# A change to a kernel

A Trainium2 kernel in raw Bass. Each change is traced through the code before it is run; then its result is given, and at the end why.

## The inputs

From the reference program:

~~~python
kernel_name = 'mk_early_fusion_d1_tok_img1024_r4_64d3b9'
~~~

The reference program's inputs, by name, type and shape:

~~~text
x: float32 [8, 512, 256, 4]
txt: float32 [8, 77, 256]
L0_tok_weight: float32 [256, 4]
L0_tok_weighted_sum: float32 [256, 256]
L0_attn_in_proj_weight: float32 [768, 256]
L0_attn_in_proj_bias: float32 [768]
L0_attn_logit_scale: float32 [16, 1, 1]
L0_attn_head_scale: float32 [16, 1, 1]
L0_attn_out_w: float32 [256, 256]
L0_attn_out_b: float32 [256]
L0_ffn_gamma1: float32 [256]
L0_ffn_Wq: float32 [256, 256]
L0_ffn_bq: float32 [256]
L0_ffn_Wdown: float32 [256, 64]
L0_ffn_bdown: float32 [64]
L0_ffn_Wup: float32 [64, 512]
L0_ffn_bup: float32 [512]
L0_ffn_Wo: float32 [256, 256]
L0_ffn_bo: float32 [256]
L0_ffn_gamma2: float32 [256]
L0_ffn_Wg: float32 [256, 8]
L0_ffn_bg: float32 [8]
L0_ffn_We: float32 [8, 256, 256]
~~~

## The kernel

This version passes the check below. Parts that the changes do not touch are left out, as marked.

~~~python
import concourse.bass as bass
from concourse import mybir
from contextlib import ExitStack
F32 = mybir.dt.float32
BF16 = mybir.dt.bfloat16
F16 = mybir.dt.float16
U32 = mybir.dt.uint32
I32 = mybir.dt.int32
ALU = mybir.AluOpType
ACT = mybir.ActivationFunctionType
AX = mybir.AxisListType
P = 128
B = 8
N_IMG, N_TXT = 512, 77
D = 256
KC = D // P
H, HD = 16, 16
FX = D * 4
XC = FX // P
IMG_TILES = N_IMG * B // P
TOKENS = (N_IMG + N_TXT) * B
TILES = -(-TOKENS // P)
TAIL = TOKENS - (TILES - 1) * P
LAT = 64
E = 8
BIG = float(2 ** 120)
RSQRT_MAGIC = 0x5F3759DF
LN_EPS, RMS_EPS = 1e-5, 1e-6
MEAN, RS, NM, RR = range(4)
XB = 6
XT = 3
MIX = 4
HEAD = range(TILES - 2, TILES + 1)
AHEAD = 4
WS = 256.0
NBIAS = 3 * D + D + D + D + E
BC = -(-NBIAS // P)
def wait(eng, sem, value):
    if not isinstance(value, int) or value > 0:
        eng.wait_ge(sem, value)
def settle(eng, sem):
    eng.wait_ge(sem, 1)
def tiles_in_order(eng, body, back, ahead, unroll=2, last_ahead=None, start=None, then=None):
    first = -(-(back + 1) // unroll) * unroll
    turns = (TILES - (last_ahead or ahead) - first) // unroll
    for i in range(-ahead if start is None else start, first):
        body(i, i % unroll)
    with eng.Fori(first // unroll, first // unroll + turns) as g:
        for p in range(unroll):
            body(g * unroll + p, p)
    for i in range(first + unroll * turns, TILES + back):
        body(i, i % unroll)
        if then:
            then(i)
def in_tail(head, i):
    if i in HEAD:
        turn = i - HEAD[-1] - 1
        head(turn, turn % 2)
def real(i, k):
    return not isinstance(i, int) or 0 <= i + k < TILES
def build(nc, x, txt, wst_in, w_rep, in_w, logit, head, out_w, g1, wq, wd, bd, wu, bu, bv, bo, bq,
          wo, g2, wg, we, biases, bscale_c, ident_c, amask_c, fmask_c, out):
    with ExitStack() as ctx, ExitStack() as phase1:
        def sb(name, shape, dt=F32, stack=ctx):
            return stack.enter_context(nc.sbuf_tensor(name, shape, dt))
        def halves(name, shape):
            return sb(name + "_h", shape, F16), sb(name + "_l", shape, F16)
        def sem(name):
            return ctx.enter_context(nc.semaphore(name))
# ... lines 70 to 72 left out
        inw_h, inw_l = halves("inw", [P, KC, 3 * D])
# ... lines 74 to 86 left out
        brow = sb("brow", [3, P * BC], BF16)
        ones3 = sb("ones3", [3, P], BF16)
        am = sb("am", [4, P + 512], BF16)
        fm = sb("fm", [2, P + 512], BF16)
# ... lines 91 to 97 left out
        vaug = [sb(f"vaug{p}", [P, H, HD + 1]) for p in range(3)]
        lat = sb("lat", [LAT + 1, P])
        lat_h, lat_l = halves("lat", [LAT + 1, P])
        qraw = sb("qraw", [P, D])
        qpad = sb("qpad", [P, H, 32])
        v48 = [sb(f"v48_{p}", [P, 16, 48]) for p in range(2)]
        def sb1(name, shape, dt=F32):
            return sb(name, shape, dt, phase1)
        def halves1(name, shape):
            return sb1(name + "_h", shape, F16), sb1(name + "_l", shape, F16)
        wst = sb1("wst", [P, 2, D])
        wrep = sb1("wrep", [P, 4, D])
        tokw = sb1("tokw", [P, XC, D])
# ... lines 111 to 129 left out
        xbuf = [sb1(f"xbuf{b}", [P, XC, P]) for b in range(XB)]
        x_t = [halves1(f"x_t{b}", [P, XC, P]) for b in range(XT)]
        st1 = sb1("st1", [P, TILES, 6])
        warm = sb1("warm", [P, 1])
        bv_s = sb1("bv_s", [P, KC])
        bank = [ctx.enter_context(nc.psum_tensor(f"bank{n}", [P, 512], F32)) for n in range(8)]
        def product(dst, a_h, a_l, b_h, b_l, chunks, start=True, stop=True):
            for c in range(chunks):
                nc.tensor.matmul(dst, a_h(c), b_h(c), start=start and c == 0, stop=False)
                nc.tensor.matmul(dst, a_h(c), b_l(c), start=False, stop=False)
                last = nc.tensor.matmul(dst, a_l(c), b_h(c), start=False, stop=stop and c == chunks - 1)
            return last
        def rows_times(dst, t_h, t_l, w_h, w_l, bias=None):
            last = product(dst, lambda c: t_h[:, c, :], lambda c: t_l[:, c, :], w_h, w_l, KC, stop=bias is None)
            if bias is not None:
                last = nc.tensor.matmul(dst, ones3[:, :], brow[:, bias], start=False, stop=True)
            return last
        wa_in, wf_in, we_in, b_in, tokw_in, c_in, txt_in, txt_zero = (
            sem(n) for n in ("wa_in", "wf_in", "we_in", "b_in", "tokw_in", "c_in", "txt_in", "txt_zero"))
        x_in = [sem(f"x_in{b}") for b in range(XB)]
# ... lines 150 to 159 left out
        def coefficients(pool, lo, hi):
# ... lines 161 to 167 left out
            nc.gpsimd.tensor_tensor(rs, rs, ln_eps[:, :].to_broadcast([P, hi - lo]), ALU.add)
            nc.gpsimd.tensor_scalar(nm, mean, -1.0, None, ALU.mult).then_inc(veps_ready, 1)
            pool.wait_ge(veps_ready, n)
            nc.gpsimd.tensor_tensor(rs, rs, neghalf[:, lo:hi], ALU.pow).then_inc(rs_ready, 1)
# ... lines 172 to 186 left out
        WU_AT, TXT_AT, BIAS_AT = 19, 5, 13
        with nc.Block() as block:
            @block.sync
            def _(sp):
                sp.dma_start(wst[:, :, :], wst_in).then_inc(tokw_in, 16)
                sp.dma_start(wrep[:, :, :], w_rep.unsqueeze(0).to_broadcast([P, 4 * D])).then_inc(tokw_in, 16)
                def tile(i):
                    if i >= XB:
                        sp.wait_ge(lo_ready, i - XB + 1)
                    sp.dma_start(xbuf[i % XB][:, :, :], x[i * P:(i + 1) * P, :]).then_inc(x_in[i % XB], 16)
                def load(sem_in, *items):
                    for dst, src in items:
                        sp.dma_start(dst, src).then_inc(sem_in, 16)
                for i in range(4):
                    tile(i)
                full = TILES - 1 - IMG_TILES
                sp.wait_ge(txt_zero, 1)
                load(txt_in, (h_all[:, IMG_TILES:TILES - 1, :], txt[0:full * P, :].rearrange("(n p) f -> p n f", p=P)),
                     (h_all[0:TAIL, TILES - 1, :], txt[full * P:full * P + TAIL, :]))
                for i in range(4, IMG_TILES):
                    tile(i)
                    if i == 5:
                        load(wa_in, (inw[:, :, :], in_w.rearrange("(c p) n -> p c n", p=P)),
                             (outw[:, :, :], out_w.rearrange("(c p) n -> p c n", p=P)), (headw[:, :], head))
                    if i == 7:
                        load(b_in, (bv_s[:, :], bv), (bo_s[:, :], bo.unsqueeze(0).to_broadcast([P, D])),
                             (bq_s[:, :], bq.unsqueeze(0).to_broadcast([P, D])), (bias_f[:, :], biases),
                             (bias_s[:, :], bscale_c), (ls[:, :], logit.unsqueeze(0).to_broadcast([P, H])))
                    if i == 9:
                        load(wf_in, (wq_s[:, :, :], wq.rearrange("(c p) n -> p c n", p=P)),
                             (wd_s[:, :, :], wd.rearrange("(c p) n -> p c n", p=P)), (wu_s[0:LAT, :], wu),
                             (wu_s[LAT:LAT + 1, :], bu.unsqueeze(0)), (g1_s[:, :], g1), (g2_s[:, :], g2))
                    if i == 10:
                        load(wf_in, (wo_s[:, :, :], wo.rearrange("(c p) n -> p c n", p=P)),
                             (wg_s[:, :, :], wg.rearrange("(c p) n -> p c n", p=P)), (bd_s[:, :], bd.unsqueeze(1)))
                    if i == 11:
                        load(c_in, (ident[:, :], ident_c), (am_f[:, :], amask_c), (fm_f[:, :], fmask_c))
                    if 12 <= i < 20 and i % 2 == 0:
                        c, k = (i - 12) // 4, (i - 12) // 2 % 2
                        load(we_in, (we_s[:, c, 4 * k:4 * k + 4, :],
                                     we[4 * k:4 * k + 4, c * P:(c + 1) * P, :].rearrange("e p f -> p e f")))
                sp.wait_ge(parts_ready, 3)
                for k in range(3):
                    sp.dma_start(brow[k:k + 1, :], bias_p[k][:, :]).then_inc(brow_in, 16)
                sp.wait_ge(brow_in, 16 * 3)
            @block.scalar
            def _(act):
                act.wait_ge(consts_ready, 1)
                nc.scalar.activation(warm[:, :], ln_eps[:, :], ACT.Copy)
                def high(i):
                    act.wait_ge(x_in[i % XB], 16 * (i // XB + 1))
                    if i >= XT:
                        act.wait_ge(mix_done, i - XT + 1)
                    nc.scalar.activation(x_t[i % XT][0][:, :, :], xbuf[i % XB][:, :, :], ACT.Copy).then_inc(hi_ready, 1)
                def keep(i):
                    act.wait_ge(mix_done, i + 1)
                    nc.scalar.activation(h_all[:, i, :], bank[i % MIX][:, 0:D], ACT.Copy, scale=1.0 / WS).then_inc(h_ready, 1)
                def piece(n):
                    w, w_h, _, of, c, part = pieces[n]
                    if n == 0:
                        act.wait_ge(wa_in, 16 * 3)
                        act.wait_ge(gains_ready, 1)
                    if n == attn_pieces:
                        act.wait_ge(wf_in, 16 * 9)
                        act.wait_ge(gains_ready, 2)
                    if n == ffn_pieces:
                        act.wait_ge(we_in, 16 * 4)
                    nc.scalar.activation(w_h[:, c, part], w[:, c, part], ACT.Identity,
                                         scale=gain[of][:, c:c + 1]).then_inc(w_hi, 1)
                high(0)
                for d in range(4):
                    act.wait_ge(tokw_f, d + 1)
                    nc.scalar.activation(tokw_h[:, 2 * d:2 * d + 2, :], tokw[:, 2 * d:2 * d + 2, :], ACT.Copy).then_inc(tokw_hi, 1)
                for i in range(1, IMG_TILES):
                    high(i)
                    if i >= XT:
                        keep(i - XT)
                    for n in due.get(i, ()):
                        piece(n)
                    if i == WU_AT:
                        nc.scalar.activation(wu_h[:, :], wu_s[:, :], ACT.Copy).then_inc(w_hi, 1)
                for i in range(IMG_TILES - XT, IMG_TILES):
                    keep(i)
            @block.gpsimd
            def _(pool):
                nc.gpsimd.memset(h_all[96:128, TILES - 1, :], 0.0).then_inc(txt_zero, 1)
                pool.wait_ge(txt_zero, 1)
                nc.gpsimd.memset(neghalf[:, :], -0.5)
                nc.gpsimd.memset(onehalf[:, :], 1.5)
                nc.gpsimd.memset(ln_eps[:, :], LN_EPS)
                nc.gpsimd.memset(rms_eps[:, :], RMS_EPS)
                nc.gpsimd.memset(gain["one"][:, :], WS)
                nc.gpsimd.memset(ones3[:, :], 1.0)
                nc.gpsimd.memset(kpad[:, :, :, :], 0.0)
                nc.gpsimd.memset(qpad[:, :, :], 0.0)
                for p in range(3):
                    nc.gpsimd.memset(vaug[p][:, :, HD:HD + 1], 1.0)
                for p in range(2):
                    nc.gpsimd.memset(v48[p][:, :, 33:48], 0.0)
                    last = nc.gpsimd.memset(v48[p][:, :, 32:33], 1.0)
                last.then_inc(consts_ready, 1)
                pool.wait_ge(consts_ready, 1)
                nc.gpsimd.memset(lat[LAT:LAT + 1, :], 1.0).then_inc(consts_ready, 1)
                pool.wait_ge(consts_ready, 2)
                coefficients(pool, IMG_TILES, TILES)
                pool.wait_ge(wa_in, 16 * 3)
                nc.gpsimd.tensor_scalar(gain["head"][:, :], headw[:, :], WS, None, ALU.mult).then_inc(gains_ready, 1)
                pool.wait_ge(b_in, 16 * 6)
                wide = bv_s[:, :].unsqueeze(2).to_broadcast([P, KC, P])
                nc.gpsimd.tensor_copy(bv_h[:, :, :], wide).then_inc(bv_ready, 1)
                pool.wait_ge(bv_ready, 1)
                nc.gpsimd.tensor_tensor(bv_l[:, :, :], wide, bv_h[:, :, :], ALU.subtract).then_inc(bv_ready, 1)
                pool.wait_ge(wf_in, 16 * 9)
                nc.gpsimd.tensor_scalar(gain["g1"][:, :], g1_s[:, :], WS, None, ALU.mult)
                nc.gpsimd.tensor_copy(gain["gate"][:, :], g2_s[:, :])
                nc.gpsimd.tensor_scalar(gain["g2"][:, :], g2_s[:, :], WS, None, ALU.mult).then_inc(gains_ready, 1)
                pool.wait_ge(c_in, 16 * 3)
                nc.gpsimd.tensor_copy(am[:, :], am_f[:, :])
                nc.gpsimd.tensor_copy(fm[:, :], fm_f[:, :]).then_inc(consts_ready, 1)
                for lo in range(0, early, 8):
                    coefficients(pool, lo, lo + 8)
            @block.vector
            def _(dve):
                def low(i):
                    dve.wait_ge(hi_ready, i + 1)
                    nc.vector.tensor_tensor(x_t[i % XT][1][:, :, :], xbuf[i % XB][:, :, :], x_t[i % XT][0][:, :, :],
                                            ALU.subtract).then_inc(lo_ready, 1)
                def weight(d):
                    if d == 0:
                        dve.wait_ge(tokw_in, 32)
                    nc.vector.scalar_tensor_tensor(out=tokw[:, 2 * d:2 * d + 2, :], in0=wst[:, :, :], scalar=WS,
                                                   in1=wrep[:, d, :].unsqueeze(1).to_broadcast([P, 2, D]),
                                                   op0=ALU.mult, op1=ALU.mult).then_inc(tokw_f, 1)
                def weight_low(d):
                    dve.wait_ge(tokw_hi, d + 1)
                    nc.vector.tensor_tensor(tokw_l[:, 2 * d:2 * d + 2, :], tokw[:, 2 * d:2 * d + 2, :],
                                            tokw_h[:, 2 * d:2 * d + 2, :], ALU.subtract).then_inc(tokw_ready, 1)
                def stats(i, n, taken, kept):
                    nc.vector.bn_stats(st1[:, i, :], h_all[:, i, :]).then_inc(taken, 1)
                    dve.wait_ge(taken, n)
                    nc.vector.bn_aggr(cf_all[:, i, 0:2], st1[:, i, :]).then_inc(kept, 1)
                def take(i):
                    dve.wait_ge(h_ready, i + 1)
                    stats(i, i + 1, st_ready, cf_ready)
                def text(n):
                    if n == 0:
                        dve.wait_ge(txt_in, 32)
                        dve.wait_ge(consts_ready, 2)
                    stats(IMG_TILES + n, n + 1, st_txt, cf_txt)
                def piece(n):
                    w, w_h, w_l, of, c, part = pieces[n]
                    dve.wait_ge(w_hi, n + 1 if n < 14 else n + 2)
                    nc.vector.scalar_tensor_tensor(out=w_l[:, c, part], in0=w[:, c, part], scalar=gain[of][:, c:c + 1],
                                                   in1=w_h[:, c, part], op0=ALU.mult, op1=ALU.subtract)
# ... lines 341 to 343 left out
                    def linked(op):
                        nonlocal n
                        n += 1
                        op.then_inc(link1, 1)
                        dve.wait_ge(link1, n)
# ... lines 349 to 380 left out
            def _(pe):
                def mix(i):
                    pe.wait_ge(lo_ready, i + 1)
                    if i >= MIX:
                        pe.wait_ge(h_ready, i - MIX + 1)
                    t_h, t_l = x_t[i % XT]
                    for c in range(XC):
                        if i == 0 and c % 2 == 0:
                            pe.wait_ge(tokw_ready, c // 2 + 1)
                        last = product(bank[i % MIX][:, 0:D], lambda _: t_h[:, c, :], lambda _: t_l[:, c, :],
                                       lambda _: tokw_h[:, c, :], lambda _: tokw_l[:, c, :], 1,
                                       start=c == 0, stop=c == XC - 1)
                    last.then_inc(mix_done, 1)
                for i in range(IMG_TILES):
                    mix(i)
                pe.wait_ge(c_in, 16 * 3)
        phase1.close()
        xn = sb("xn", [P, D])
        xt_h, xt_l = halves("xt", [P, KC, P])
# ... lines 400 to 441 left out
        gate = [sb(f"gate{p}", [P, E]) for p in range(2)]
        acc = sb("acc", [P, D])
        res = sb("res", [P, D])
        names = ("ls_ready", "a_xn", "a_xnps", "a_xth", "a_xtl", "a_qkm", "a_vm", "a_sq", "a_qkr", "a_v", "a_ss", "a_half",
                 "a_shift", "a_guess", "a_lsq", "a_qk", "a_qkt", "a_s", "a_max", "a_sub", "a_exp", "a_prt", "a_av", "a_rsum",
                 "a_on", "a_onps", "a_onh", "a_onl", "a_out", "a_h", "a_st", "a_mv", "a_keep", "p_newton", "p_rn", "p_kpad", "p_bias",
                 "bvec_ps", "bvec_ready")
        (ls_ready, a_xn, a_xnps, a_xth, a_xtl, a_qkm, a_vm, a_sq, a_qkr, a_v, a_ss, a_half,
         a_shift, a_guess, a_lsq, a_qk, a_qkt, a_s, a_max, a_sub, a_exp, a_prt, a_av, a_rsum,
         a_on, a_onps, a_onh, a_onl, a_out, a_h, a_st, a_mv, a_keep, p_newton, p_rn, p_kpad, p_bias,
         bvec_ps, bvec_ready) = map(sem, names)
        b_xt, b_qk, b_v, b_s, b_o, b_ot, b_out = bank[0:7]
        p_mv, p_var, p_rs, p_ms, p_mse, p_rms, p_rr, p_all = (
            sem(n) for n in ("p_mv", "p_var", "p_rs", "p_ms", "p_mse", "p_rms", "p_rr", "p_all"))
        def ffn_coefficients(pool, j):
            at = bass.ds(j, 1)
            nc.gpsimd.tensor_copy(mv3[:, :], cf_all[:, at, 0:2].squeeze(1)).then_inc(p_mv, 1)
# ... lines 459 to 475 left out
            settle(pool, consts_ready)
            pool.wait_ge(p_rr, j + 1)
            nc.gpsimd.tensor_copy(cf_all[:, at, :], cf[:, :].unsqueeze(1)).then_inc(p_all, 1)
        names = ("f_hn", "f_hnps", "f_hth", "f_htl", "f_q", "f_down", "f_lat", "f_lath", "f_latl", "f_qraw", "f_qpad", "f_kv", "f_kvt", "f_qt",
                 "f_s", "f_max", "f_sub", "f_exp", "f_prt", "f_av", "f_of", "f_rsum", "f_on", "f_onps", "f_onh", "f_onl",
                 "f_wo", "f_x2", "f_ss2", "f_h2", "f_h2ps", "f_h2h", "f_h2l", "f_gate", "f_gmax", "f_gexp", "f_grec",
                 "f_gmul", "f_we", "f_comb", "f_acc", "f_x1", "p_x1", "p_hx2", "p_t2", "p_r2", "out_done")
        (f_hn, f_hnps, f_hth, f_htl, f_q, f_down, f_lat, f_lath, f_latl, f_qraw, f_qpad, f_kv, f_kvt, f_qt,
         f_s, f_max, f_sub, f_exp, f_prt, f_av, f_of, f_rsum, f_on, f_onps, f_onh, f_onl,
         f_wo, f_x2, f_ss2, f_h2, f_h2ps, f_h2h, f_h2l, f_gate, f_gmax, f_gexp, f_grec,
         f_gmul, f_we, f_comb, f_acc, f_x1, p_x1, p_hx2, p_t2, p_r2, out_done) = map(sem, names)
        b_turn, b_q, b_kv, b_we, b_s3, b_o3, b_hn = bank[0], bank[1], bank[2], bank[3:5], bank[5], bank[6], bank[7]
        b_down, b_gate, b_wo = b_turn[0:LAT, D:D + P], b_q[:, D:D + E], b_hn[:, 0:D]
        EP = 2
        STEPS = E // EP
        def ffn_pe(pe):
            def experts(i, p, s):
                if real(i, -2):
                    wait(pe, f_comb, (i - 2) * STEPS + s - 1)
                    rows_times(b_we[s % 2][:, :], *h2_t[p], lambda c: we_h[:, c, s * EP:(s + 1) * EP, :],
                               lambda c: we_l[:, c, s * EP:(s + 1) * EP, :]).then_inc(f_we, 1)
            def scores(pairs):
                for pair in pairs:
                    for j in range(4):
                        q = slice(32 * j, 32 * j + 32)
                        last = nc.tensor.matmul(b_s3[q, pair * 32:pair * 32 + 32],
                                                fq_t[q, 2 * pair:2 * pair + 2, :].rearrange("r t h -> r (t h)"),
                                                kv_t[q, :, 2 * pair:2 * pair + 2],
                                                start=False, stop=True, skip_group_check=True)
                return last
            def sums(pairs, p):
                for pair in pairs:
                    for j in range(4):
                        q = slice(32 * j, 32 * j + 32)
                        last = nc.tensor.matmul(b_o3[q, pair * 32:pair * 32 + 32], v48[p][q, pair, 16:48],
                                                pr_t[0][q, pair, :], start=True, stop=True)
                return last
            def body(i, p):
                if real(i, 0):
                    pe.wait_ge(f_qt, i + 1)
                    nc.tensor.matmul(b_s3[:, :], fm[:, 0:P], fm[:, P:], start=True, stop=True,
                                     skip_group_check=True)
                    scores(range(0, 8))
                if real(i, -1):
                    pe.wait_ge(f_on, i)
                    wait(pe, f_h2l, i - 1)
                    if real(i, 0):
                        pe.wait_ge(f_lat, i + 1)
                    for c in range(KC):
                        last = nc.tensor.transpose(b_turn[:, c * P:(c + 1) * P],
                                                   on[:, :, :].rearrange("p h d -> p (h d)")[:, c * P:(c + 1) * P],
                                                   ident[:, :])
                    last.then_inc(f_onps, 1)
                if real(i, 1):
                    pe.wait_ge(f_htl, i + 2)
                    wait(pe, f_gexp, i - 1)
                    rows_times(b_q[:, 0:D], hn_h, hn_l, lambda c: wq_h[:, c, :],
                               lambda c: wq_l[:, c, :]).then_inc(f_q, 1)
                if real(i, 0):
                    scores(range(8, 16)).then_inc(f_s, 1)
                experts(i, p, 0)
                if real(i, 1):
                    wait(pe, f_onl, i)
                    product(b_down, lambda c: wd_h[:, c, :], lambda c: wd_l[:, c, :], lambda c: hn_h[:, c, :],
                            lambda c: hn_l[:, c, :], KC).then_inc(f_down, 1)
                experts(i, p, 1)
                if real(i, -1):
                    pe.wait_ge(f_onl, i)
                    rows_times(b_wo, on_h, on_l, lambda c: wo_h[:, c, :], lambda c: wo_l[:, c, :]).then_inc(f_wo, 1)
                if real(i, 1):
                    pe.wait_ge(f_latl, i + 2)
                    wait(pe, f_kvt, i + 1)
                    nc.tensor.matmul(b_kv[:, :], lat_h[:, :], wu_h[:, :], start=True, stop=False)
                    nc.tensor.matmul(b_kv[:, :], lat_h[:, :], wu_l[:, :], start=False, stop=False)
                    nc.tensor.matmul(b_kv[:, :], lat_l[:, :], wu_h[:, :], start=False, stop=True).then_inc(f_kv, 1)
                if real(i, 0):
                    settle(pe, c_in)
# ... lines 553 to 558 left out
                if real(i, -1):
                    pe.wait_ge(f_h2, i)
                    for c in range(KC):
                        last = nc.tensor.transpose(b_turn[:, c * P:(c + 1) * P], h2[:, c * P:(c + 1) * P], ident[:, :])
                    last.then_inc(f_h2ps, 1)
                if real(i, 2):
                    pe.wait_ge(f_hn, i + 3)
                    wait(pe, f_x2, i)
                    for c in range(KC):
                        last = nc.tensor.transpose(b_hn[:, c * P:(c + 1) * P], hn[:, c * P:(c + 1) * P], ident[:, :])
                    last.then_inc(f_hnps, 1)
                experts(i, p, 3)
                if real(i, -1):
# ... lines 572 to 574 left out
                    rows_times(b_gate, *h2_t[1 - p], lambda c: wg_h[:, c, :], lambda c: wg_l[:, c, :],
                               slice(6 * D, 6 * D + E)).then_inc(f_gate, 1)
            return body
        def ffn_act(act):
            def body(i, p):
                if real(i, -1):
                    act.wait_ge(f_onps, i)
                    wait(act, f_wo, i - 1)
                    nc.scalar.activation(on_h[:, :, :], b_turn[:, 0:D], ACT.Copy).then_inc(f_onh, 1)
                if real(i, 1):
                    act.wait_ge(f_q, i + 2)
                    wait(act, f_qpad, i + 1)
                    nc.scalar.activation(qraw[:, :], b_q[:, 0:D], ACT.Copy, scale=1.0 / WS).then_inc(f_qraw, 1)
                if real(i, 0):
                    act.wait_ge(f_sub, i + 1)
                    wait(act, f_prt, i)
                    nc.scalar.activation(pr[:, :, :], sc[:, :, :], ACT.Exp, scale=HD ** -0.5).then_inc(f_exp, 1)
                if real(i, 1):
                    act.wait_ge(f_down, i + 2)
                    wait(act, f_latl, i + 1)
                    nc.scalar.activation(lat[0:LAT, :], b_down, ACT.Identity, bias=bd_s[:, :],
                                         scale=1.0 / WS).then_inc(f_lat, 1)
                    act.wait_ge(f_lat, i + 2)
                    wait(act, f_kv, i + 1)
                    nc.scalar.activation(lat_h[:, :], lat[:, :], ACT.Copy).then_inc(f_lath, 1)
                if real(i, -1):
                    act.wait_ge(f_x2, i)
                    wait(act, p_t2, i - 1)
                    nc.scalar.activation(junk[:, :], x2[:, :], ACT.Square, scale=D ** -0.5,
                                         accum_out=ss2[:, :]).then_inc(f_ss2, 1)
                if real(i, 0):
                    settle(act, ls_ready)
                    wait(act, p_x1, i)
                    act.wait_ge(p_all, i + 1)
                    at = bass.ds(i, 1)
                    nc.scalar.activation(x1[:, :], h_all[:, at, :].squeeze(1), ACT.Identity,
                                         bias=cf_all[:, at, NM:NM + 1].squeeze(1),
                                         scale=cf_all[:, at, RS:RS + 1].squeeze(1)).then_inc(f_x1, 1)
                if real(i, -1):
                    act.wait_ge(f_h2ps, i)
                    wait(act, f_gate, i - 2)
                    wait(act, f_we, (i - 2) * STEPS)
                    nc.scalar.activation(h2_t[1 - p][0][:, :, :], b_turn[:, 0:D], ACT.Copy).then_inc(f_h2h, 1)
                if real(i, 2):
                    act.wait_ge(f_hnps, i + 3)
                    wait(act, f_down, i + 2)
                    nc.scalar.activation(hn_h[:, :, :], b_hn[:, 0:D], ACT.Copy).then_inc(f_hth, 1)
                if real(i, -1):
                    act.wait_ge(f_gmax, i)
                    wait(act, f_gmul, i - 1)
                    nc.scalar.activation(gexp[:, :], b_gate, ACT.Exp, bias=gmax[:, :],
                                         accum_out=gsum[:, :]).then_inc(f_gexp, 1)
            return body
        def ffn_dve(dve):
            def combine(i, p, s):
                if not real(i, -2):
                    return
                dve.wait_ge(f_we, (i - 2) * STEPS + s + 1)
                if s == 0:
                    dve.wait_ge(f_gmul, i - 1)
                    dve.wait_ge(p_hx2, i - 1)
                else:
                    dve.wait_ge(f_comb, (i - 2) * STEPS + s)
                for k in range(EP):
                    e = s * EP + k
                    if k:
                        dve.wait_ge(f_acc, (i - 2) * STEPS + s + 1)
                    if e == E - 1:
                        wait(dve, out_done, (i - 2) * 16)
# ... lines 644 to 725 left out
        def ffn_pool(pool):
            def body(i, p):
                if real(i, 1):
                    pool.wait_ge(f_qraw, i + 2)
                    wait(pool, f_qt, i + 1)
                    nc.gpsimd.tensor_tensor(qpad[:, :, 0:HD], qraw[:, :].rearrange("p (h d) -> p h d", d=HD),
                                            bq_s[:, :].rearrange("p (h d) -> p h d", d=HD), ALU.add).then_inc(f_qpad, 1)
                if real(i, AHEAD) and real(i, 0):
                    ffn_coefficients(pool, i + AHEAD)
                if real(i, -1):
                    pool.wait_ge(f_ss2, i)
                    nc.gpsimd.tensor_tensor(t2[:, :], ss2[:, :], rms_eps[:, :], ALU.add).then_inc(p_t2, 1)
                    pool.wait_ge(p_t2, i)
                    wait(pool, f_h2, i - 1)
                    nc.gpsimd.tensor_tensor(r2[:, :], t2[:, :], neghalf[:, 0:1], ALU.pow).then_inc(p_r2, 1)
                    settle(pool, consts_ready)
                    wait(pool, f_acc, (i - 3) * STEPS + 1)
                    nc.gpsimd.tensor_tensor(hx2[1 - p][:, :], h_all[:, bass.ds(i - 1, 1), :].squeeze(1), x2[:, :],
                                            ALU.add).then_inc(p_hx2, 1)
                if real(i, 0):
                    pool.wait_ge(f_x1, i + 1)
                    wait(pool, f_x2, i)
                    nc.gpsimd.tensor_tensor(x1b[:, :], x1[:, :], bo_s[:, :], ALU.add).then_inc(p_x1, 1)
            return body
        with nc.Block() as block:
            @block.tensor
            def _(pe):
                def sums(i, p, half):
                    if not real(i, -1):
                        return
                    if half == 0:
                        settle(pe, c_in)
                        pe.wait_ge(a_prt, i)
                        pe.wait_ge(a_v, i)
                    for h in range(half * 8, half * 8 + 8):
                        for j in range(4):
                            q = slice(32 * j, 32 * j + 32)
                            last = nc.tensor.matmul(b_o[q, h * 17:h * 17 + 17], pr_t[(p + 2) % 3][q, h, :],
                                                    vaug[(p + 2) % 3][q, h, :], start=True, stop=True)
                    if half == 1:
                        last.then_inc(a_av, 1)
                def scores(pairs):
                    for pair in pairs:
                        for j in range(4):
                            q = slice(32 * j, 32 * j + 32)
                            last = nc.tensor.matmul(b_s[q, pair * 64:pair * 64 + 64], q_t[q, pair, :], k_t[q, pair, :],
                                                    start=False, stop=True, skip_group_check=True)
                    return last
                def body(i, p):
                    if real(i, 0):
                        pe.wait_ge(a_qkt, i + 1)
                        wait(pe, a_sub, i)
                        nc.tensor.matmul(b_s[:, :], am[:, 0:P], am[:, P:], start=True, stop=True,
                                         skip_group_check=True)
                        scores(range(0, 4))
                    if real(i, 0):
                        scores(range(4, 8)).then_inc(a_s, 1)
                    if real(i, -2):
                        pe.wait_ge(a_onl, i - 1)
                        wait(pe, a_h, i - 2)
                        if isinstance(i, int) and i == 2:
                            pe.wait_ge(bvec_ready, 1)
                        rows_times(b_out[:, 0:D], on_h, on_l, lambda c: outw_h[:, c, :], lambda c: outw_l[:, c, :]).then_inc(a_out, 1)
                    if real(i, 3):
                        pe.wait_ge(a_xn, i + 4)
                        wait(pe, a_xtl, i + 3)
                        for c in range(KC):
                            last = nc.tensor.transpose(b_xt[:, c * P:(c + 1) * P], xn[:, c * P:(c + 1) * P], ident[:, :])
                        last.then_inc(a_xnps, 1)
                    sums(i, p, 0)
                    sums(i, p, 1)
                    if real(i, 2):
                        pe.wait_ge(a_xtl, i + 3)
                        wait(pe, a_qkr, i + 2)
                        rows_times(b_qk[:, :], xt_h, xt_l, lambda c: inw_h[:, c, 0:2 * D],
                                   lambda c: inw_l[:, c, 0:2 * D], slice(0, 2 * D)).then_inc(a_qkm, 1)
                    if real(i, 2):
                        wait(pe, a_v, i + 2)
                        rows_times(b_v[:, 0:D], xt_h, xt_l, lambda c: inw_h[:, c, 2 * D:3 * D],
                                   lambda c: inw_l[:, c, 2 * D:3 * D]).then_inc(a_vm, 1)
                    if real(i, -1):
                        pe.wait_ge(a_on, i)
                        for c in range(KC):
                            last = nc.tensor.transpose(b_ot[:, c * P:(c + 1) * P],
                                                       on[:, :, :].rearrange("p h d -> p (h d)")[:, c * P:(c + 1) * P],
                                                       ident[:, :])
                        last.then_inc(a_onps, 1)
                rows_times(b_out[:, 0:D], bv_h, bv_l, lambda c: outw_h[:, c, :], lambda c: outw_l[:, c, :],
                           slice(3 * D, 4 * D)).then_inc(bvec_ps, 1)
                head = ffn_pe(pe)
                tiles_in_order(pe, body, 2, 3, 3, then=lambda i: in_tail(head, i))
            @block.scalar
            def _(act):
                nc.scalar.activation(ls[:, :], ls[:, :], ACT.Exp).then_inc(ls_ready, 1)
                def body(i, p):
                    if real(i, 3):
                        settle(act, tokw_ready)
                        wait(act, a_xnps, i + 3)
                        at = bass.ds(i + 3, 1)
                        nc.scalar.activation(xn[:, :], h_all[:, at, :].squeeze(1), ACT.Identity,
                                             bias=cf_all[:, at, NM:NM + 1].squeeze(1),
                                             scale=cf_all[:, at, RS:RS + 1].squeeze(1)).then_inc(a_xn, 1)
                    if real(i, 0):
                        act.wait_ge(a_sub, i + 1)
                        wait(act, a_prt, i)
                        nc.scalar.activation(pr[:, :, :], sc[:, :, :], ACT.Exp).then_inc(a_exp, 1)
                    if real(i, 2):
                        act.wait_ge(a_qkm, i + 3)
                        wait(act, a_ss, i + 2)
                        nc.scalar.activation(sq[:, :, :], b_qk[:, :], ACT.Square, scale=1.0 / WS).then_inc(a_sq, 1)
                        wait(act, a_qk, i)
                        nc.scalar.activation(qkr[(p + 2) % 3][:, :], b_qk[:, :], ACT.Copy, scale=1.0 / WS).then_inc(a_qkr, 1)
                    if real(i, 3):
                        act.wait_ge(a_xnps, i + 4)
                        wait(act, a_vm, i + 3)
                        nc.scalar.activation(xt_h[:, :, :], b_xt[:, 0:D], ACT.Copy).then_inc(a_xth, 1)
                    if real(i, -1):
                        act.wait_ge(a_onps, i)
                        wait(act, a_out, i - 1)
                        nc.scalar.activation(on_h[:, :, :], b_ot[:, 0:D], ACT.Copy).then_inc(a_onh, 1)
                    if real(i, 2):
                        act.wait_ge(a_vm, i + 3)
                        wait(act, a_av, i)
                        nc.scalar.activation(vaug[(p + 2) % 3][:, :, 0:HD], b_v[:, 0:D], ACT.Copy, scale=1.0 / WS).then_inc(a_v, 1)
                head = ffn_act(act)
                tiles_in_order(act, body, 2, 3, 3, then=lambda i: in_tail(head, i))
            @block.vector
            def _(dve):
                s3 = b_s[:, :].rearrange("p (h m) -> p h m", h=H)
                o3 = b_o[:, 0:H * 17].rearrange("p (h d) -> p h d", d=17)
                dve.wait_ge(bvec_ps, 1)
                nc.vector.tensor_scalar(bvec[:, :], b_out[:, 0:D], 1.0 / WS, None, ALU.mult).then_inc(bvec_ready, 1)
                def body(i, p):
                    if real(i, 0):
                        dve.wait_ge(a_s, i + 1)
                        nc.vector.tensor_reduce(smax[:, :], s3, AX.X, ALU.max).then_inc(a_max, 1)
                    if real(i, -2):
# ... lines 863 to 866 left out
                        nc.vector.scalar_tensor_tensor(out=hi, in0=b_out[:, 0:D], scalar=1.0 / WS, in1=hi,
                                                       op0=ALU.mult, op1=ALU.add).then_inc(a_h, 1)
                    if real(i, 0):
                        dve.wait_ge(a_max, i + 1)
                        wait(dve, a_exp, i)
                        nc.vector.tensor_tensor(sc[:, :, :], s3, smax[:, :].unsqueeze(2).to_broadcast([P, H, 32]),
                                                ALU.subtract).then_inc(a_sub, 1)
                    if real(i, -2):
                        settle(dve, tokw_ready)
                        dve.wait_ge(a_h, i - 1)
                        nc.vector.bn_stats(st[:, :], hi).then_inc(a_st, 1)
                        settle(dve, tokw_ready)
# ... lines 879 to 892 left out
                    if real(i, -1):
                        dve.wait_ge(a_av, i)
                        nc.vector.reciprocal(rsum[:, :], o3[:, :, HD:HD + 1]).then_inc(a_rsum, 1)
                    if real(i, 1):
                        dve.wait_ge(a_qkr, i + 2)
                        dve.wait_ge(a_lsq, i + 2)
                        nc.vector.tensor_tensor(qn[:, :, :], qkr[(p + 1) % 3][:, 0:D].rearrange("p (h d) -> p h d", d=HD),
# ... lines 900 to 932 left out
            def _(pool):
                coefficients(pool, early, IMG_TILES)
                def body(i, p):
                    if real(i, 2):
                        n = 11 * (i + 2)
                        for k in range(3):
                            for m, (o, a, b, op) in enumerate(((rt, rn, rn, ALU.mult), (rt, rt, half_ss, ALU.mult),
                                                               (rt, onehalf, rt, ALU.subtract), (rn, rn, rt, ALU.mult))):
                                if k == 0 and m == 0:
                                    pool.wait_ge(a_guess, i + 3)
                                else:
                                    pool.wait_ge(p_newton, n + 4 * k + m)
                                step = nc.gpsimd.tensor_tensor(o[:, :], a[:, :], b[:, :], op)
                                step.then_inc(p_newton if (k, m) != (2, 3) else p_rn, 1)
                        raw = qkr[(p + 2) % 3]
                        settle(pool, consts_ready)
                        pool.wait_ge(a_qkr, i + 3)
                        pool.wait_ge(p_rn, i + 3)
                        wait(pool, a_qkt, i + 2)
                        nc.gpsimd.tensor_tensor(kpad[:, :, 0:4:3, :], raw[:, D:2 * D].rearrange("p (a s d) -> p a s d", s=2, d=HD),
                                                rn[:, H:].rearrange("p (a s) -> p a s", s=2).unsqueeze(3).to_broadcast([P, 8, 2, HD]),
                                                ALU.mult).then_inc(p_kpad, 1)
                    if real(i, 1):
                        if isinstance(i, int) and i == -1:
                            pool.wait_ge(bvec_ready, 1)
                        settle(pool, consts_ready)
                        pool.wait_ge(a_xn, i + 2)
                        hi = h_all[:, bass.ds(i + 1, 1), :].squeeze(1)
                        nc.gpsimd.tensor_tensor(hi, hi, bvec[:, :], ALU.add).then_inc(p_bias, 1)
                head = ffn_pool(pool)
                def then(i):
                    k = i + 1 - HEAD[0]
                    for j in range(2 * k, 2 * k + 2):
                        if 0 <= j < AHEAD:
                            pool.wait_ge(a_keep, j + 1)
                            ffn_coefficients(pool, j)
                    in_tail(head, i)
                tiles_in_order(pool, body, 2, 3, 3, then=then)
        with nc.Block() as block:
            @block.tensor
            def _(pe):
                tiles_in_order(pe, ffn_pe(pe), 2, 3, start=0)
            @block.scalar
            def _(act):
                tiles_in_order(act, ffn_act(act), 2, 3, start=0)
            @block.vector
            def _(dve):
                tiles_in_order(dve, ffn_dve(dve), 2, 3, start=0)
            @block.gpsimd
            def _(pool):
                tiles_in_order(pool, ffn_pool(pool), 2, 3, last_ahead=AHEAD, start=0)
            @block.sync
            def _(sp):
                with sp.Fori(0, TILES - 1) as i:
                    sp.wait_ge(f_comb, (i + 1) * STEPS)
                    sp.dma_start(out[bass.ds(i * P, P), :], res[:, :]).then_inc(out_done, 16)
                sp.wait_ge(f_comb, TILES * STEPS)
                sp.dma_start(out[(TILES - 1) * P:TOKENS, :], res[0:TAIL, :]).then_inc(out_done, 16)
                sp.wait_ge(out_done, TILES * 16)
def kernel(**inputs):
# ... lines 993 to 996 left out
    def rows(t):
        return np.ascontiguousarray(np.swapaxes(t, 0, 1)).reshape(t.shape[0] * t.shape[1], -1)
    def columns(v):
        return v.reshape(KC, P).T
    p, c = np.arange(P), np.arange(512)
    def mask(group, of_row, of_column):
        k = np.arange(group)[:, None]
        return np.concatenate([(of_row(p) == k), (of_column(c) != k) * -BIG], axis=1).astype(np.float32)
# ... lines 1005 to 1026 left out
    for name, v in arrays.items():
        put[f"in_{name}"] = np.ascontiguousarray(v)
        args[name] = nc.dram_tensor(f"in_{name}", v.shape, mybir.dt.from_np(v.dtype), kind="ExternalInput").ap()
    out = nc.dram_tensor("out", (TOKENS, D), F32, kind="ExternalOutput").ap()
# ... lines 1031 to 1035 left out
~~~

## The check

Each version is built for the chip and then run in the instruction-level simulator with its race detector on. The run must end, and the outputs must be finite and agree with the reference within bounds. A version can fail by a data race, a semaphore race, a deadlock, NaN or inf, wrong values, a read of memory that it has not written, or a refusal by the build. The simulator fills memory that was never written with NaN and refuses most reads of bytes that still belong to an earlier tile. The race detector takes semaphore waits and drains, with what follows from them, as order. Queue order serves between TensorE's matmuls and transposes, except in the row-tile case below; on another engine it does not order a compute instruction's write after an earlier compute instruction's read, whatever the distance. It also counts as data races, when nothing orders them, two engines on one PSUM bank and 32-partition quadrant, reads included; two matmuls from different row tiles of one tiling mode into one bank and quadrant; and two Pool instructions in which different Q7 cores both read or both write the same 16 partitions, the cores being counted from each operand's start partition. A wait on an engine's compute instruction covers its earlier compute instructions. Most reads of SBUF or PSUM bytes last written under another tensor's name are refused, padding included.

## Change 1, to the kernel above

~~~diff
--- before.py
+++ after.py
@@ -101,6 +101,9 @@
         qraw = sb("qraw", [P, D])
         qpad = sb("qpad", [P, H, 32])
         v48 = [sb(f"v48_{p}", [P, 16, 48]) for p in range(2)]
+        amask = sb("amask", [P, 512])
+        fmask = sb("fmask", [P, 512])
+        qkbias = sb("qkbias", [P, 512])
         def sb1(name, shape, dt=F32):
             return sb(name, shape, dt, phase1)
         def halves1(name, shape):
@@ -133,14 +136,16 @@
         warm = sb1("warm", [P, 1])
         bv_s = sb1("bv_s", [P, KC])
         bank = [ctx.enter_context(nc.psum_tensor(f"bank{n}", [P, 512], F32)) for n in range(8)]
-        def product(dst, a_h, a_l, b_h, b_l, chunks, start=True, stop=True):
+        def product(dst, a_h, a_l, b_h, b_l, chunks, start=True, stop=True, onto=False):
             for c in range(chunks):
-                nc.tensor.matmul(dst, a_h(c), b_h(c), start=start and c == 0, stop=False)
-                nc.tensor.matmul(dst, a_h(c), b_l(c), start=False, stop=False)
-                last = nc.tensor.matmul(dst, a_l(c), b_h(c), start=False, stop=stop and c == chunks - 1)
+                nc.tensor.matmul(dst, a_h(c), b_h(c), start=start and c == 0, stop=False, skip_group_check=onto)
+                nc.tensor.matmul(dst, a_h(c), b_l(c), start=False, stop=False, skip_group_check=onto)
+                last = nc.tensor.matmul(dst, a_l(c), b_h(c), start=False, stop=stop and c == chunks - 1,
+                                        skip_group_check=onto)
             return last
-        def rows_times(dst, t_h, t_l, w_h, w_l, bias=None):
-            last = product(dst, lambda c: t_h[:, c, :], lambda c: t_l[:, c, :], w_h, w_l, KC, stop=bias is None)
+        def rows_times(dst, t_h, t_l, w_h, w_l, bias=None, onto=False):
+            last = product(dst, lambda c: t_h[:, c, :], lambda c: t_l[:, c, :], w_h, w_l, KC, start=not onto,
+                           stop=bias is None, onto=onto)
             if bias is not None:
                 last = nc.tensor.matmul(dst, ones3[:, :], brow[:, bias], start=False, stop=True)
             return last
@@ -445,11 +450,11 @@
         names = ("ls_ready", "a_xn", "a_xnps", "a_xth", "a_xtl", "a_qkm", "a_vm", "a_sq", "a_qkr", "a_v", "a_ss", "a_half",
                  "a_shift", "a_guess", "a_lsq", "a_qk", "a_qkt", "a_s", "a_max", "a_sub", "a_exp", "a_prt", "a_av", "a_rsum",
                  "a_on", "a_onps", "a_onh", "a_onl", "a_out", "a_h", "a_st", "a_mv", "a_keep", "p_newton", "p_rn", "p_kpad", "p_bias",
-                 "bvec_ps", "bvec_ready")
+                 "bvec_ps", "bvec_ready", "mask_ps", "mask_ready", "a_mask", "a_bias")
         (ls_ready, a_xn, a_xnps, a_xth, a_xtl, a_qkm, a_vm, a_sq, a_qkr, a_v, a_ss, a_half,
          a_shift, a_guess, a_lsq, a_qk, a_qkt, a_s, a_max, a_sub, a_exp, a_prt, a_av, a_rsum,
          a_on, a_onps, a_onh, a_onl, a_out, a_h, a_st, a_mv, a_keep, p_newton, p_rn, p_kpad, p_bias,
-         bvec_ps, bvec_ready) = map(sem, names)
+         bvec_ps, bvec_ready, mask_ps, mask_ready, a_mask, a_bias) = map(sem, names)
         b_xt, b_qk, b_v, b_s, b_o, b_ot, b_out = bank[0:7]
         p_mv, p_var, p_rs, p_ms, p_mse, p_rms, p_rr, p_all = (
             sem(n) for n in ("p_mv", "p_var", "p_rs", "p_ms", "p_mse", "p_rms", "p_rr", "p_all"))
@@ -479,11 +484,11 @@
         names = ("f_hn", "f_hnps", "f_hth", "f_htl", "f_q", "f_down", "f_lat", "f_lath", "f_latl", "f_qraw", "f_qpad", "f_kv", "f_kvt", "f_qt",
                  "f_s", "f_max", "f_sub", "f_exp", "f_prt", "f_av", "f_of", "f_rsum", "f_on", "f_onps", "f_onh", "f_onl",
                  "f_wo", "f_x2", "f_ss2", "f_h2", "f_h2ps", "f_h2h", "f_h2l", "f_gate", "f_gmax", "f_gexp", "f_grec",
-                 "f_gmul", "f_we", "f_comb", "f_acc", "f_x1", "p_x1", "p_hx2", "p_t2", "p_r2", "out_done")
+                 "f_gmul", "f_we", "f_comb", "f_acc", "f_x1", "p_x1", "p_hx2", "p_t2", "p_r2", "f_mask", "out_done")
         (f_hn, f_hnps, f_hth, f_htl, f_q, f_down, f_lat, f_lath, f_latl, f_qraw, f_qpad, f_kv, f_kvt, f_qt,
          f_s, f_max, f_sub, f_exp, f_prt, f_av, f_of, f_rsum, f_on, f_onps, f_onh, f_onl,
          f_wo, f_x2, f_ss2, f_h2, f_h2ps, f_h2h, f_h2l, f_gate, f_gmax, f_gexp, f_grec,
-         f_gmul, f_we, f_comb, f_acc, f_x1, p_x1, p_hx2, p_t2, p_r2, out_done) = map(sem, names)
+         f_gmul, f_we, f_comb, f_acc, f_x1, p_x1, p_hx2, p_t2, p_r2, f_mask, out_done) = map(sem, names)
         b_turn, b_q, b_kv, b_we, b_s3, b_o3, b_hn = bank[0], bank[1], bank[2], bank[3:5], bank[5], bank[6], bank[7]
         b_down, b_gate, b_wo = b_turn[0:LAT, D:D + P], b_q[:, D:D + E], b_hn[:, 0:D]
         EP = 2
@@ -511,11 +516,6 @@
                                                 pr_t[0][q, pair, :], start=True, stop=True)
                 return last
             def body(i, p):
-                if real(i, 0):
-                    pe.wait_ge(f_qt, i + 1)
-                    nc.tensor.matmul(b_s3[:, :], fm[:, 0:P], fm[:, P:], start=True, stop=True,
-                                     skip_group_check=True)
-                    scores(range(0, 8))
                 if real(i, -1):
                     pe.wait_ge(f_on, i)
                     wait(pe, f_h2l, i - 1)
@@ -526,6 +526,15 @@
                                                    on[:, :, :].rearrange("p h d -> p (h d)")[:, c * P:(c + 1) * P],
                                                    ident[:, :])
                     last.then_inc(f_onps, 1)
+                if real(i, 0):
+                    settle(pe, c_in)
+                    pe.wait_ge(f_qt, i + 1)
+                    if isinstance(i, int) and i == 0:
+                        nc.tensor.matmul(b_s3[:, :], fm[:, 0:P], fm[:, P:], start=True, stop=True,
+                                         skip_group_check=True)
+                    else:
+                        pe.wait_ge(f_mask, i)
+                    scores(range(0, 8))
                 if real(i, 1):
                     pe.wait_ge(f_htl, i + 2)
                     wait(pe, f_gexp, i - 1)
@@ -589,6 +598,9 @@
                     act.wait_ge(f_sub, i + 1)
                     wait(act, f_prt, i)
                     nc.scalar.activation(pr[:, :, :], sc[:, :, :], ACT.Exp, scale=HD ** -0.5).then_inc(f_exp, 1)
+                if real(i, 0) and real(i, 1):
+                    act.wait_ge(f_sub, i + 1)
+                    nc.scalar.activation(b_s3[:, :], fmask[:, :], ACT.Copy).then_inc(f_mask, 1)
                 if real(i, 1):
                     act.wait_ge(f_down, i + 2)
                     wait(act, f_latl, i + 1)
@@ -772,11 +784,14 @@
                                                     start=False, stop=True, skip_group_check=True)
                     return last
                 def body(i, p):
+                    if real(i, 1):
+                        wait(pe, a_v, i + 1)
+                        rows_times(b_v[:, 0:D], xt_h, xt_l, lambda c: inw_h[:, c, 2 * D:3 * D],
+                                   lambda c: inw_l[:, c, 2 * D:3 * D]).then_inc(a_vm, 1)
                     if real(i, 0):
+                        settle(pe, c_in)
                         pe.wait_ge(a_qkt, i + 1)
-                        wait(pe, a_sub, i)
-                        nc.tensor.matmul(b_s[:, :], am[:, 0:P], am[:, P:], start=True, stop=True,
-                                         skip_group_check=True)
+                        pe.wait_ge(a_mask, i + 1)
                         scores(range(0, 4))
                     if real(i, 0):
                         scores(range(4, 8)).then_inc(a_s, 1)
@@ -796,13 +811,9 @@
                     sums(i, p, 1)
                     if real(i, 2):
                         pe.wait_ge(a_xtl, i + 3)
-                        wait(pe, a_qkr, i + 2)
+                        pe.wait_ge(a_bias, i + 3)
                         rows_times(b_qk[:, :], xt_h, xt_l, lambda c: inw_h[:, c, 0:2 * D],
-                                   lambda c: inw_l[:, c, 0:2 * D], slice(0, 2 * D)).then_inc(a_qkm, 1)
-                    if real(i, 2):
-                        wait(pe, a_v, i + 2)
-                        rows_times(b_v[:, 0:D], xt_h, xt_l, lambda c: inw_h[:, c, 2 * D:3 * D],
-                                   lambda c: inw_l[:, c, 2 * D:3 * D]).then_inc(a_vm, 1)
+                                   lambda c: inw_l[:, c, 0:2 * D], onto=True).then_inc(a_qkm, 1)
                     if real(i, -1):
                         pe.wait_ge(a_on, i)
                         for c in range(KC):
@@ -812,11 +823,19 @@
                         last.then_inc(a_onps, 1)
                 rows_times(b_out[:, 0:D], bv_h, bv_l, lambda c: outw_h[:, c, :], lambda c: outw_l[:, c, :],
                            slice(3 * D, 4 * D)).then_inc(bvec_ps, 1)
+                nc.tensor.matmul(b_s[:, :], am[:, 0:P], am[:, P:], start=True, stop=True)
+                nc.tensor.matmul(b_ot[:, :], fm[:, 0:P], fm[:, P:], start=True, stop=True)
+                nc.tensor.matmul(b_qk[:, :], ones3[:, :], brow[:, 0:2 * D], start=True, stop=True).then_inc(mask_ps, 1)
                 head = ffn_pe(pe)
                 tiles_in_order(pe, body, 2, 3, 3, then=lambda i: in_tail(head, i))
             @block.scalar
             def _(act):
                 nc.scalar.activation(ls[:, :], ls[:, :], ACT.Exp).then_inc(ls_ready, 1)
+                act.wait_ge(mask_ps, 1)
+                nc.scalar.activation(qkbias[:, :], b_qk[:, :], ACT.Copy)
+                nc.scalar.activation(amask[:, :], b_s[:, :], ACT.Copy)
+                nc.scalar.activation(fmask[:, :], b_ot[:, :], ACT.Copy).then_inc(mask_ready, 1)
+                act.wait_ge(mask_ready, 1)
                 def body(i, p):
                     if real(i, 3):
                         settle(act, tokw_ready)
@@ -825,16 +844,26 @@
                         nc.scalar.activation(xn[:, :], h_all[:, at, :].squeeze(1), ACT.Identity,
                                              bias=cf_all[:, at, NM:NM + 1].squeeze(1),
                                              scale=cf_all[:, at, RS:RS + 1].squeeze(1)).then_inc(a_xn, 1)
+                    if real(i, 1):
+                        act.wait_ge(a_vm, i + 2)
+                        wait(act, a_av, i - 1)
+                        nc.scalar.activation(vaug[(p + 1) % 3][:, :, 0:HD], b_v[:, 0:D], ACT.Copy, scale=1.0 / WS).then_inc(a_v, 1)
                     if real(i, 0):
                         act.wait_ge(a_sub, i + 1)
                         wait(act, a_prt, i)
                         nc.scalar.activation(pr[:, :, :], sc[:, :, :], ACT.Exp).then_inc(a_exp, 1)
+                    if real(i, 1):
+                        wait(act, a_sub, i + 1)
+                        nc.scalar.activation(b_s[:, :], amask[:, :], ACT.Copy).then_inc(a_mask, 1)
                     if real(i, 2):
                         act.wait_ge(a_qkm, i + 3)
                         wait(act, a_ss, i + 2)
                         nc.scalar.activation(sq[:, :, :], b_qk[:, :], ACT.Square, scale=1.0 / WS).then_inc(a_sq, 1)
                         wait(act, a_qk, i)
                         nc.scalar.activation(qkr[(p + 2) % 3][:, :], b_qk[:, :], ACT.Copy, scale=1.0 / WS).then_inc(a_qkr, 1)
+                    if real(i, 3):
+                        wait(act, a_qkr, i + 3)
+                        nc.scalar.activation(b_qk[:, :], qkbias[:, :], ACT.Copy).then_inc(a_bias, 1)
                     if real(i, 3):
                         act.wait_ge(a_xnps, i + 4)
                         wait(act, a_vm, i + 3)
@@ -843,10 +872,6 @@
                         act.wait_ge(a_onps, i)
                         wait(act, a_out, i - 1)
                         nc.scalar.activation(on_h[:, :, :], b_ot[:, 0:D], ACT.Copy).then_inc(a_onh, 1)
-                    if real(i, 2):
-                        act.wait_ge(a_vm, i + 3)
-                        wait(act, a_av, i)
-                        nc.scalar.activation(vaug[(p + 2) % 3][:, :, 0:HD], b_v[:, 0:D], ACT.Copy, scale=1.0 / WS).then_inc(a_v, 1)
                 head = ffn_act(act)
                 tiles_in_order(act, body, 2, 3, 3, then=lambda i: in_tail(head, i))
             @block.vector
~~~

### Trace

1. The diff, hunk by hunk.
 - SBUF: `amask`, `fmask`, `qkbias`, each `[P, 512]` F32, on the outer stack.
 - `product` and `rows_times` gain `onto`, which clears `start` and sets `skip_group_check`.
 - Semaphores: `mask_ps`, `mask_ready`, `a_mask`, `a_bias`, `f_mask`.
 - FFN TensorE: first scores move behind the `on` transposes; the `fm` matmul into `b_s3` (bank 5) stays only at i = 0, later trips wait `f_mask`.
 - FFN ScalarE: `fmask` is copied to `b_s3`.
 - Attention TensorE: the V product (`b_v`, bank 2) moves one trip later, to the top; the `am` matmul and the wait `a_sub` leave; QK accumulates onto bank 1 after `a_bias`, its `a_qkr` wait gone.
 - Prologue: three matmuls into banks 3, 5, 1 and three ScalarE copies out.
 - Attention ScalarE: `vaug` moves; copies into `b_s` and `b_qk` are added.

2. Sizes. TOKENS = 589 · 8 = 4712, TILES = 37, TAIL = 104. The attention loop runs i = -3..2 statically, then from 3 in threes, then a static end to 38. On TensorE, ScalarE and VectorE the FFN loop runs 0..3, then 4..33, then 34..38. The new SBUF is 6 KiB per partition; many allocations are left out, so a total cannot be formed.

3. Prologue. Who writes the three tiles first? `b_s`, `b_ot` and `b_qk` get full 512-column matmuls with `start=True`; only the third increments `mask_ps`. Matmuls complete in program order, so it covers all three. ScalarE waits `mask_ps` 1, copies, and waits `mask_ready` 1, which orders the SBUF writes before later reads and the PSUM reads before its later writes to those banks. `am`, `fm` and `brow` were filled in the previous Block; the `bvec_ps` product already depends on that Block boundary for `brow` and `ones3`.

4. Do ScalarE seeds survive? The Trainium skill, on PSUM, says ScalarE writes leave the written-bits alone, and a matmul without the first flag adds where the bit is set, else overwrites. Bank 3: `am` sets bits over 128 partitions × 512 columns; scores use `start=False`, and no later attention matmul starts in bank 3. Bank 1: the bias matmul sets all bits and QK is now always `start=False`. Bank 5 in the FFN: the `fm` matmul at i = 0 sets all bits again, after bank 5 served `b_ot`, and `b_s3` sees no other start. Each seed is therefore added to, not lost.

5. Mask values. `amask` holds 0 or -2^120, exactly what `am` left before. `qkbias` is the sum of three `brow` parts at the same WS scale as before; bias-first changes only fp32 rounding. The copies have fp32 inputs and outputs, legal for ScalarE into PSUM.

6. `a_mask`. ScalarE at i copies for tile i+1, reaching count i+2; TensorE at i waits i+1. i = -1: count 1, no `a_sub` needed. i = 0: TensorE waits 1; ScalarE then waits `a_sub` 1 and reaches 2. i = 10: TensorE waits 11, made at i = 9. i = 36 waits 37, made at i = 35. DVE reads `s3` for `smax` and then for `sc`; the wait on `a_sub` covers both, so neither the removed TensorE wait nor a bank conflict is left open.

7. `a_bias`. ScalarE at i reaches i+4 after waiting `a_qkr` i+3; TensorE at i waits i+3. i = -3: count 1; i = -2: TensorE waits 1 for tile 0. i = 10 waits 13, made at i = 9. Tile 36 at i = 34 waits 37, made at i = 33, the last trip of `real(i, 3)`. The explicit `a_qkr` wait also orders both of ScalarE's own reads of `b_qk` before its overwrite.

8. V and `vaug`. TensorE at i multiplies tile i+1. Is `xt` still that tile? QK at i-1 already waited `a_xtl` i+2, which is tile i+1. ScalarE's `xt_h` write waits `a_vm` i+3, meaning V of tile i+2 is finished, now at TensorE's i+1. `vaug[(p + 1) % 3]` at i = -1 has p = 2, slot 0. At i it reuses the slot of tile i-2, and `a_av` i-1 closes that. `b_v` reuse waits `a_v` i+1, made at ScalarE's i-1. `sums` at i waits `a_v` i for tile i-1, which matches.

9. Does the later V close a cycle? ScalarE at i stands at `xt_h` until TensorE starts i+1. TensorE first finishes i, needing `a_xn`, `a_bias` and `a_mask` from earlier ScalarE places, and `a_on` i from DVE. Before `xt_h`, ScalarE has issued xn, vaug, exp, the mask, sq, qkr and the bias, so DVE has `a_exp`, `a_sq` and `a_qkr`. V at i+1 needs `a_v` i+2, issued earlier at the same i.
 A cycle would need DVE to stand at `xt_l` of the same i before its `a_on`. Those DVE lines are partly left out; `rsum`, the reciprocal that normalising needs, is printed right after the `a_av` wait and ahead of the `qn` work. The printed lines show no cycle.

10. First trips. i = -3: xn 0, bias, transpose 0, xt 0. i = -2: xn 1, transpose 1, QK 0; `xt` 1 waits `a_vm` 1. TensorE at i = -1 needs no `a_v` (0), does V 0 and releases it. ScalarE then does vaug 0 at i = -1. At i = 35 V takes tile 36; `xt_h` ended at i = 33. No count is left over.

11. FFN order. Could moving the first scores behind `f_on` starve DVE? `f_s` came from the second half of the scores, already behind the same `f_on`, `f_h2l` and `f_lat` waits. No producer now waits on something it did not wait on before.

12. `f_mask`. ScalarE at i reaches i+1 for i = 0..35, after `f_sub` i+1; TensorE waits i. i = 1 waits 1, i = 20 waits 20, i = 36 waits 36. Inside the loop i is not an int, so the wait is taken; i = 0 is static and takes the matmul. The DVE body is left out, but the copy stands behind the subtraction, which reads the scores last: `sc`, not `b_s3`, feeds exp.

13. Overlap at the tail. The FFN head runs at i = 35..37 as turns -3..-1. Turn -1 writes banks 1, 2 and 0. Bank 1 was last read at ScalarE's i = 34, bank 2 at i = 35, and `hn_h`, whose chain (`f_hth`, `f_htl`) gates turn -1, comes after both. The last seeds are at i = 33 (bank 1) and i = 35 (bank 3). Banks 3 and 5 are untouched by these turns.

14. Tiling and arguments. Score tiles keep row tile j in quadrant j, and seeding by ScalarE removes full-bank matmuls rather than adding any. `rows_times` still takes its bias fifth after `dst`, so the gate call is unchanged.

15. Weighing. No printed line gives a race, a stale bit or a wrong count. The riskiest new access is ScalarE's write of `b_s` beside DVE's reads, closed by `wait(act, a_sub, i + 1)`; next is `xt_h` against the delayed V, closed by `wait(act, a_vm, i + 3)`. What remains is the left-out DVE order and the SBUF total. The forecast is a pass.

Verdict before the run: it passes the check (chance of passing: 78 in 100).

### Result

The version passed the check. It also gave the right result on a Trainium2 chip.

## Why change 1 passed

A near version failed with a data race:

~~~text
PsumBankConflict: PSUM bank conflict (core 0): Activation WRITE(bank5) and the earlier DVE READ(bank5) both use PSUM bank 5, partitions 0-31, and nothing orders them: the earlier instruction is DVE instruction #847 and engine Activation is only synchronized with DVE instructions through #846.
Prior Instruction I-3781 : DVE TensorTensor wait:S[a_out]>=36 out=[dt.float16@on_t_l_set:[[256, 128], [1, 256]]] in=[dt.float32@bank5_set:[[512, 128], [1, 256]], dt.float16@on_t_h_set:[[256, 128], [1, 256]]] op=AluOpType.subtract  update:S[a_onl]++1
[cut]
~~~

From that version to this one (the hunks that bear on the fault; 4 others are left out):

~~~diff
--- before.py
+++ after.py
@@ -517,9 +517,4 @@
                 return last
             def body(i, p):
-                if real(i, 0):
-                    settle(pe, c_in)
-                    pe.wait_ge(f_qt, i + 1)
-                    pe.wait_ge(f_mask, i + 1)
-                    scores(range(0, 8))
                 if real(i, -1):
                     pe.wait_ge(f_on, i)
@@ -532,4 +527,13 @@
                                                    ident[:, :])
                     last.then_inc(f_onps, 1)
+                if real(i, 0):
+                    settle(pe, c_in)
+                    pe.wait_ge(f_qt, i + 1)
+                    if isinstance(i, int) and i == 0:
+                        nc.tensor.matmul(b_s3[:, :], fm[:, 0:P], fm[:, P:], start=True, stop=True,
+                                         skip_group_check=True)
+                    else:
+                        pe.wait_ge(f_mask, i)
+                    scores(range(0, 8))
                 if real(i, 1):
                     pe.wait_ge(f_htl, i + 2)
@@ -595,6 +599,6 @@
                     wait(act, f_prt, i)
                     nc.scalar.activation(pr[:, :, :], sc[:, :, :], ACT.Exp, scale=HD ** -0.5).then_inc(f_exp, 1)
-                if real(i, 1):
-                    wait(act, f_sub, i + 1)
+                if real(i, 0) and real(i, 1):
+                    act.wait_ge(f_sub, i + 1)
                     nc.scalar.activation(b_s3[:, :], fmask[:, :], ACT.Copy).then_inc(f_mask, 1)
                 if real(i, 1):
~~~

The weak spot is bank 5, which is `b_ot` in attention and `b_s3` in the FFN, across the overlapped head. At attention i = 37, `in_tail` runs FFN turn 37 - 37 - 1 = -1.

The near version guarded its seed with `if real(i, 1)`. That holds at turn -1, and `wait(act, f_sub, i + 1)` then asks for 0, so `wait` emits nothing. ScalarE's copy into `b_s3` is the only printed ScalarE write to bank 5. The message's DVE instruction reads bank 5 into `on_t_l` and raises `a_onl`; its `a_out` >= 36 fits the last tile, and ScalarE was synchronized only through the instruction before it.

The message supplies the rule: two engines touched one bank and quadrant with nothing ordering them. The Trainium skill calls the same pairing a real collision on the chip.

Here `if real(i, 0) and real(i, 1):` drops the turn -1 seed. Tile 0's mask comes from the `fm` matmul at i = 0, in the next Block, and TensorE had already passed `pe.wait_ge(a_onl, i - 1)` with 37 at i = 38. Seeds for later tiles always have a real `act.wait_ge(f_sub, i + 1)`. The same matmul sets the bank's written-bits, so those seeds are added to, as the PSUM page describes.

The trace in hindsight. The forecast was right. Step 13 came nearest with banks 3 and 5 "untouched by these turns", but neither it nor step 15 names the guard or the `a_onl` wait that protect bank 5; `b_s` was ranked riskiest instead.

Step 11 is false: "No producer now waits on something it did not wait on before". `f_s` now stands behind `f_mask`, as step 12 itself uses.

Step 14 is false: "removes full-bank matmuls rather than adding any". The prologue adds three, into `b_s`, `b_ot` and `b_qk`.

Step 13's "writes banks 1, 2 and 0" is incomplete: turn -1 also transposes into bank 7.

Steps 9 and 12 rested partly on left-out DVE lines. The pass settles their order and the unsummed SBUF space for the simulator; the separate chip run also gave right values.

To carry over. When a PSUM bank is seeded ahead by another engine in an overlapped loop, evaluate the seed's guard and wait at the negative head turns, where a wait count of 0 emits no wait while the previous phase may still be reading that bank under another name.
